# A change to a kernel

A Trainium2 kernel in raw Bass. Each change is traced through the code before it is run; then its result is given, and at the end why.

## The inputs

From the reference program:

~~~python
kernel_name = 'mk_dlrm_tower_d1_rec_r8_325c94'
~~~

The reference program's inputs, by name, type and shape:

~~~text
dense_ctx: float32 [2048, 16]
ids: int32 [2048, 40]
tbl_0: float32 [12500, 64]
tbl_1: float32 [1250, 64]
tbl_2: float32 [1250, 64]
tbl_3: float32 [125000, 64]
tbl_4: float32 [1250, 64]
tbl_5: float32 [12500, 64]
tbl_6: float32 [125000, 64]
tbl_7: float32 [1000, 64]
tbl_8: float32 [1000, 64]
tbl_9: float32 [125000, 64]
tbl_10: float32 [12500, 64]
tbl_11: float32 [1250, 64]
tbl_12: float32 [12500, 64]
tbl_13: float32 [1250, 64]
tbl_14: float32 [1000, 64]
tbl_15: float32 [1250, 64]
tbl_16: float32 [1250, 64]
tbl_17: float32 [1250, 64]
tbl_18: float32 [1250, 64]
tbl_19: float32 [1250, 64]
tbl_20: float32 [1000, 64]
tbl_21: float32 [1000, 64]
tbl_22: float32 [1250, 64]
tbl_23: float32 [1000, 64]
tbl_24: float32 [1250, 64]
tbl_25: float32 [12500, 64]
tbl_26: float32 [12500, 64]
tbl_27: float32 [1250, 64]
tbl_28: float32 [1250, 64]
tbl_29: float32 [12500, 64]
tbl_30: float32 [1250, 64]
tbl_31: float32 [1000, 64]
tbl_32: float32 [1000, 64]
tbl_33: float32 [1000, 64]
tbl_34: float32 [1000, 64]
tbl_35: float32 [1250, 64]
tbl_36: float32 [1250, 64]
tbl_37: float32 [1000, 64]
tbl_38: float32 [1000, 64]
tbl_39: float32 [1250, 64]
W_top1: float32 [796, 512]
b_top1: float32 [512]
W_top2: float32 [512, 256]
b_top2: float32 [256]
W_top3: float32 [256, 1]
L0_rec_W: float32 [780, 64, 64]
~~~

## The kernel

This version passes the check below.

~~~python
import concourse.bass as bass
import concourse.mybir as mybir
import numpy as np
from contextlib import ExitStack
B, F, D, DENSE = 2048, 40, 64, 16
N1, N2 = 512, 256
P128 = 128
GROUPS = 2
GB = B // GROUPS
HALF = 512
CHUNKS = GB // HALF
TILES = GB // P128
PAIRS = F // 2
def block_list():
    out = []
    for k in reversed(range(PAIRS)):
        for i in (2 * k + 1, 2 * k):
            out += [(i, jp) for jp in range(PAIRS - 1, k, -1)]
        out.append((2 * k, k))
    return out
BLOCKS = block_list()
NB = len(BLOCKS)
QUADS = NB // 4
ZQ = 16
ZT = -(-QUADS // ZQ)
DENSE_ROW = 16
W_COLS = 2 * D
LOAD_BLOCKS = 8
FIELDS = F - 1
START = {}
for _n, (_i, _jp) in enumerate(BLOCKS):
    START.setdefault(_i, _n)
COUNT = {i: sum(1 for a, _ in BLOCKS if a == i) for i in START}
def z_place(n, half):
    q, strip = n // 4, n % 4
    return 32 * strip + 2 * (q % ZQ) + half, q // ZQ
U_SLOTS, P_SLOTS, WF_SLOTS, WQ_SLOTS = 3, 8, 2, 3
MLP_STEPS = N1 // P128 + N2 // P128 + 1
def tr_at(r):
    return (r - 1) ** 2 if r >= 2 else -6 + 2 * r
def pe_order():
    steps = []
    for g in range(GROUPS):
        for r in range(PAIRS):
            at = tr_at(r)
            steps.append((g * NB + at - 0.5, ("tr", g, r)))
        for n in range(NB):
            steps.append((g * NB + n, ("main", g, n)))
        for q in range(QUADS):
            at = g * NB + 4 * q + 5.2
            steps.append((min(at, g * NB + NB - 0.6), ("red", g, q)))
        for m in range(MLP_STEPS):
            steps.append((g * NB + NB - 0.55 + 0.001 * m, ("mlp", g, m)))
    return [s for _, s in sorted(steps, key=lambda x: x[0])]
PE_STEPS = pe_order()
U_USES = [s for s in PE_STEPS if s[0] != "red"]
U_AT = {s: k for k, s in enumerate(U_USES)}
def field_seq(g, f):
    return g * FIELDS + (FIELDS - 1 - f)
def hi_key(g, f):
    return g * NB - 2.0 if f == FIELDS - 1 else g * NB + START[f + 1] + min(0.5 * COUNT[f + 1], 3.0) + 0.1
def act_order():
    steps = []
    for g in range(GROUPS):
        for r in range(PAIRS):
            at = tr_at(r)
            steps.append((g * NB + at - 0.4, ("v", g, r)))
        for f in range(FIELDS):
            steps.append((hi_key(g, f), ("hi", g, f)))
        for q in range(QUADS):
            steps.append((g * NB + 4 * q - 8, ("wh", g, q)))
        for t in range(ZT):
            q = min(ZQ * (t + 1), QUADS) - 1
            steps.append((min(g * NB + 4 * q + 5.5, g * NB + NB - 0.58), ("z", g, t)))
        for m in range(MLP_STEPS):
            steps.append((g * NB + NB - 0.55 + 0.001 * m, ("mlp", g, m)))
    return [s for _, s in sorted(steps, key=lambda x: x[0])]
def dve_order():
    steps = []
    for g in range(GROUPS):
        for n in range(NB):
            steps.append((g * NB + n, ("mul", g, n)))
        for f in range(FIELDS):
            steps.append((hi_key(g, f) + 0.05, ("lo", g, f)))
    return [s for _, s in sorted(steps, key=lambda x: x[0])]
def sp_order():
    steps = []
    for g in range(GROUPS):
        for r in range(PAIRS):
            before = tr_at(r - 1) if r else -8
            steps.append((g * NB + max(before + 0.3, tr_at(r) - 8), ("nat", g, r)))
        for f in range(FIELDS):
            at = hi_key(g, f + 1) + 0.07 if f < FIELDS - 1 else g * NB - 2.1
            steps.append((at, ("dup", g, f)))
        for c in range(NB // LOAD_BLOCKS):
            steps.append((g * NB + LOAD_BLOCKS * c - 19, ("w", g, c)))
    return [s for _, s in sorted(steps, key=lambda x: x[0])]
AHEAD, PACE = 2.5, 3.9
def pool_order():
    total = GROUPS * PAIRS * TILES * 2
    steps, done = [], 0
    for w in range(GROUPS * QUADS):
        g, q = divmod(w, QUADS)
        pairs = min((4 * q + 3) ** 0.5 + AHEAD, PAIRS)
        need = min(total, max(int((g * PAIRS + pairs) * TILES * 2) + 4, int(PACE * w)))
        steps += [("gather", x) for x in range(done, need)]
        done = max(done, need)
        steps.append(("wl", w))
    return steps
STAGE_TILES = 4
UNIT = STAGE_TILES * 2
def build(nc, ids, tables, dense_t, w_blocks, w1, b1, w2, b2, w3, y):
    fp32, fp32r, i32 = mybir.dt.float32, mybir.dt.float32r, mybir.dt.int32
    ALU = mybir.AluOpType
    ACT = mybir.ActivationFunctionType
    emb = nc.dram_tensor("emb_scratch", [GROUPS, PAIRS, GB, P128], fp32, kind="Internal").ap()
    ctx = ExitStack()
    with ctx:
        def sb(name, shape, dt=fp32):
            return ctx.enter_context(nc.sbuf_tensor(name, shape, dt))
        def sem(name):
            return ctx.enter_context(nc.semaphore(name))
        V = sb("V", [P128, PAIRS, GB])
        dup = sb("dup", [P128, GB])
        hl = sb("hl", [P128, 2, GB], fp32r)
        wf = sb("wf", [P128, WF_SLOTS, LOAD_BLOCKS * W_COLS])
        wh = sb("wh", [P128, WQ_SLOTS, 4 * W_COLS], fp32r)
        wl = sb("wl", [P128, WQ_SLOTS, 4 * W_COLS], fp32r)
        P = sb("P", [P128, P_SLOTS, GB])
        z = sb("z", [P128, ZT, GB])
        w1s = sb("w1s", [P128, ZT, N1])
        w2s = sb("w2s", [P128, N1 // P128, N2])
        w3s = sb("w3s", [P128, N2 // P128])
        b1s = sb("b1s", [P128, N1 // P128])
        b2s = sb("b2s", [P128, N2 // P128])
        stage = sb("stage", [P128, 2, STAGE_TILES, P128])
        nat = sb("nat", [P128, TILES, P128])
        idx = sb("idx", [P128, GROUPS * TILES, F], i32)
        ident = sb("ident", [P128, P128])
        sel = sb("sel", [P128, 62])
        Ups = ctx.enter_context(nc.psum_tensor("Ups", [P128, U_SLOTS, GB], fp32))
        Zps = ctx.enter_context(nc.psum_tensor("Zps", [P128, GB], fp32))
        consts_loaded = sem("consts_loaded")
        idx_loaded = sem("idx_loaded")
        ident_zeroed = sem("ident_zeroed")
        ident_ready = sem("ident_ready")
        sel_zeroed = sem("sel_zeroed")
        sel_ready = sem("sel_ready")
        gathered = [sem("gathered0"), sem("gathered1")]
        emb_written = [sem("emb_written0"), sem("emb_written1")]
        nat_loaded = sem("nat_loaded")
        dup_loaded = sem("dup_loaded")
        wf_loaded = [sem("wf_loaded0"), sem("wf_loaded1")]
        dense_loaded = sem("dense_loaded")
        tr_done = sem("tr_done")
        main_done = sem("main_done")
        red_done = sem("red_done")
        mlp_done = sem("mlp_done")
        mul_done = sem("mul_done")
        lo_done = sem("lo_done")
        v_done = sem("v_done")
        hi_done = sem("hi_done")
        wh_done = sem("wh_done")
        z_done = sem("z_done")
        mlp_out = sem("mlp_out")
        wl_done = sem("wl_done")
        y_written = sem("y_written")
        block = ctx.enter_context(nc.Block())
        def wait(eng, s, value):
            if value > 0:
                eng.wait_ge(s, value)
        @block.sync
        def _(sp):
            sp.dma_start(idx[:, :, :], ids.rearrange("(t p) f -> p t f", p=P128)).then_inc(idx_loaded, 16)
            for dst, src in (
                (w1s[:, :, :], w1), (w2s[:, :, :], w2.rearrange("(k p) n -> p k n", p=P128)),
                (w3s[:, :], w3),
                (b1s[:, :], b1),
                (b2s[:, :], b2),
            ):
                sp.dma_start(dst, src).then_inc(consts_loaded, 16)
            for kind, g, x in sp_order():
                if kind == "w":
                    c = g * (NB // LOAD_BLOCKS) + x
                    wait(sp, wl_done, 2 * (c - 1))
                    wait(sp, wh_done, 2 * (c - 1))
                    for h in range(2):
                        sp.dma_start(wf[D * h:D * h + D, c % WF_SLOTS, :],
                                     w_blocks[:, x * LOAD_BLOCKS * W_COLS:(x + 1) * LOAD_BLOCKS * W_COLS]
                                     ).then_inc(wf_loaded[c % WF_SLOTS], 16)
                elif kind == "nat":
                    m = g * PAIRS + x
                    wait(sp, tr_done, m)
                    wait(sp, emb_written[0], 16 * (m + 1))
                    wait(sp, emb_written[1], 16 * (m + 1))
                    sp.dma_start(nat[:, :, :], emb[g, x].rearrange("(t p) c -> p t c", p=P128)
                                 ).then_inc(nat_loaded, 16)
                else:
                    s = field_seq(g, x)
                    wait(sp, lo_done, s)
                    wait(sp, v_done, g * PAIRS + PAIRS - x // 2)
                    for h in range(2):
                        sp.dma_start(dup[D * h:D * h + D, :],
                                     V[D * (x % 2):D * (x % 2) + D, x // 2, :]).then_inc(dup_loaded, 16)
            sp.wait_ge(y_written, 16 * GROUPS)
        @block.gpsimd
        def _(pool):
            pool.memset(ident[:, :], 0.0).then_inc(ident_zeroed, 1)
            pool.wait_ge(ident_zeroed, 1)
            pool.affine_select(out=ident[:, :], in_=ident[:, :], compare_op=ALU.not_equal, fill=1.0, base=0,
                               pattern=[[-1, P128]], channel_multiplier=1).then_inc(ident_ready, 1)
            pool.wait_ge(idx_loaded, 16)
            n_units = GROUPS * PAIRS * 2
            def write_out(u):
                g, rest = divmod(u, PAIRS * 2)
                r, h = divmod(rest, 2)
                pool.wait_ge(gathered[u % 2], 16 * UNIT * (u // 2 + 1))
                rows = slice(h * STAGE_TILES * P128, (h + 1) * STAGE_TILES * P128)
                pool.dma_start(emb[g, r, rows, :].rearrange("(t p) c -> p t c", p=P128), stage[:, u % 2, :, :]
                               ).then_inc(emb_written[u % 2], 16)
            for kind, x in pool_order():
                if kind == "gather":
                    u, k = divmod(x, UNIT)
                    g, rest = divmod(u, PAIRS * 2)
                    r, h = divmod(rest, 2)
                    t, f = k // 2, k % 2
                    if k == 0 and u >= 2:
                        pool.wait_ge(emb_written[u % 2], 16 * (u // 2))
                    field = 2 * (PAIRS - 1 - r) + f
                    tile = g * TILES + h * STAGE_TILES + t
                    pool.indirect_dma_start(
                        out=stage[:, u % 2, t, D * f:D * f + D], out_offset=None, in_=tables[field][:, :],
                        in_offset=bass.IndirectOffsetOnAxis(ap=idx[:, tile, field:field + 1], axis=0),
                    ).then_inc(gathered[u % 2], 16)
                    if k == 3 and u >= 1:
                        write_out(u - 1)
                    if u == n_units - 1 and k == UNIT - 1:
                        write_out(u)
                else:
                    c = x // 2
                    pool.wait_ge(wf_loaded[c % WF_SLOTS], 32 * (c // WF_SLOTS + 1))
                    pool.wait_ge(wh_done, x + 1)
                    wait(pool, main_done, 4 * (x - WQ_SLOTS + 1))
                    half = slice((x % 2) * 4 * W_COLS, (x % 2 + 1) * 4 * W_COLS)
                    pool.tensor_tensor(wl[:, x % WQ_SLOTS, :], wf[:, c % WF_SLOTS, half], wh[:, x % WQ_SLOTS, :],
                                       ALU.subtract).then_inc(wl_done, 1)
        @block.scalar
        def _(act):
            act.wait_ge(consts_loaded, 16 * 5)
            for kind, g, x in act_order():
                if kind == "v":
                    slot = U_AT[("tr", g, x)] % U_SLOTS
                    act.wait_ge(tr_done, g * PAIRS + x + 1)
                    if g:
                        act.wait_ge(mul_done, (g - 1) * NB + NB - PAIRS + x + 1)
                    act.copy(V[:, PAIRS - 1 - x, :], Ups[:, slot, :]).then_inc(v_done, 1)
                elif kind == "hi":
                    s = field_seq(g, x)
                    act.wait_ge(dup_loaded, 32 * (s + 1))
                    if s >= 2:
                        g2, f2 = divmod(s - 2, FIELDS)
                        f2 = FIELDS - 1 - f2
                        act.wait_ge(main_done, g2 * NB + START[f2] + COUNT[f2])
                    act.copy(hl[:, s % 2, :], dup[:, :]).then_inc(hi_done, 1)
                elif kind == "wh":
                    w = g * QUADS + x
                    c = w // 2
                    act.wait_ge(wf_loaded[c % WF_SLOTS], 32 * (c // WF_SLOTS + 1))
                    wait(act, main_done, 4 * (w - WQ_SLOTS + 1))
                    wait(act, wl_done, w - WQ_SLOTS + 1)
                    half = slice((w % 2) * 4 * W_COLS, (w % 2 + 1) * 4 * W_COLS)
                    act.copy(wh[:, w % WQ_SLOTS, :], wf[:, c % WF_SLOTS, half]).then_inc(wh_done, 1)
                elif kind == "z":
                    act.wait_ge(red_done, g * QUADS + min(ZQ * (x + 1), QUADS))
                    act.copy(z[:, x, :], Zps[:, :]).then_inc(z_done, 1)
                    if x == ZT - 1:
                        act.wait_ge(z_done, (g + 1) * ZT)
                        act.dma_start(z[DENSE_ROW:DENSE_ROW + DENSE, x, :],
                                      dense_t[:, g * GB:(g + 1) * GB]).then_inc(dense_loaded, 16)
                else:
                    slot = U_AT[("mlp", g, x)] % U_SLOTS
                    act.wait_ge(mlp_done, g * MLP_STEPS + x + 1)
                    if x < 4:
                        act.activation(P[:, x, :], Ups[:, slot, :], ACT.Relu, bias=b1s[:, x:x + 1]
                                       ).then_inc(mlp_out, 1)
                    elif x < 6:
                        act.activation(P[:, x, :], Ups[:, slot, :], ACT.Relu, bias=b2s[:, x - 4:x - 3]
                                       ).then_inc(mlp_out, 1)
                    else:
                        act.copy(P[0:1, 6, :], Ups[0:1, slot, :]).then_inc(mlp_out, 1)
                        act.wait_ge(mlp_out, (g + 1) * MLP_STEPS)
                        act.dma_start(y[g * GB:(g + 1) * GB, :].rearrange("n o -> o n"), P[0:1, 6, :]
                                      ).then_inc(y_written, 16)
        @block.vector
        def _(dve):
            dve.memset(sel[:, :], 0.0).then_inc(sel_zeroed, 1)
            dve.wait_ge(sel_zeroed, 1)
            dve.memset(sel[0:D, 30:31], 1.0).then_inc(sel_ready, 1)
            dve.memset(sel[D:P128, 31:32], 1.0).then_inc(sel_ready, 1)
            for kind, g, x in dve_order():
                if kind == "mul":
                    n = g * NB + x
                    slot = U_AT[("main", g, x)] % U_SLOTS
                    dve.wait_ge(main_done, n + 1)
                    dve.wait_ge(v_done, g * PAIRS + PAIRS - BLOCKS[x][1])
                    wait(dve, red_done, (n - P_SLOTS) // 4 + 1)
                    if g and x < P_SLOTS:
                        dve.wait_ge(y_written, 16 * g)
                        dve.wait_ge(mlp_done, MLP_STEPS * g)
                    dve.tensor_tensor(P[:, n % P_SLOTS, :], Ups[:, slot, :], V[:, BLOCKS[x][1], :], ALU.mult
                                      ).then_inc(mul_done, 1)
                else:
                    s = field_seq(g, x)
                    dve.wait_ge(hi_done, s + 1)
                    dve.tensor_tensor(hl[D:P128, s % 2, :], dup[D:P128, :], hl[D:P128, s % 2, :], ALU.subtract
                                      ).then_inc(lo_done, 1)
        @block.tensor
        def _(pe):
            pe.wait_ge(ident_ready, 1)
            pe.wait_ge(sel_ready, 2)
            pe.wait_ge(consts_loaded, 16 * 5)
            def wait_slot(step):
                k = U_AT[step] - U_SLOTS
                if k < 0:
                    return
                kind, g, x = U_USES[k]
                if kind == "main":
                    pe.wait_ge(mul_done, g * NB + x + 1)
                elif kind == "tr":
                    pe.wait_ge(v_done, g * PAIRS + x + 1)
                else:
                    pe.wait_ge(mlp_out, g * MLP_STEPS + x + 1)
            for step in PE_STEPS:
                kind, g, x = step
                if kind != "red":
                    wait_slot(step)
                    slot = U_AT[step] % U_SLOTS
                if kind == "tr":
                    m = g * PAIRS + x
                    pe.wait_ge(nat_loaded, 16 * (m + 1))
                    for t in range(TILES):
                        last = pe.transpose(Ups[:, slot, P128 * t:P128 * (t + 1)], nat[:, t, :], ident[:, :])
                    last.then_inc(tr_done, 1)
                elif kind == "main":
                    i = BLOCKS[x][0]
                    w, s = g * QUADS + x // 4, field_seq(g, i)
                    pe.wait_ge(wh_done, w + 1)
                    pe.wait_ge(wl_done, w + 1)
                    pe.wait_ge(lo_done, s + 1)
                    cols = slice((x % 4) * W_COLS, (x % 4 + 1) * W_COLS)
                    for c in range(CHUNKS):
                        out = Ups[:, slot, HALF * c:HALF * (c + 1)]
                        v = hl[:, s % 2, HALF * c:HALF * (c + 1)]
                        pe.matmul(out, wh[:, w % WQ_SLOTS, cols], v, start=True, stop=False)
                        last = pe.matmul(out, wl[:, w % WQ_SLOTS, cols], v, start=False, stop=True)
                    last.then_inc(main_done, 1)
                elif kind == "red":
                    q = x % ZQ
                    pe.wait_ge(mul_done, g * NB + 4 * x + 4)
                    if q == 0:
                        wait(pe, z_done, g * ZT + x // ZQ)
                    for c in range(CHUNKS):
                        for strip in range(4):
                            n = g * NB + 4 * x + strip
                            last = pe.matmul(Zps[32 * strip:32 * strip + 32, HALF * c:HALF * (c + 1)],
                                             sel[:, 30 - 2 * q:62 - 2 * q],
                                             P[:, n % P_SLOTS, HALF * c:HALF * (c + 1)],
                                             start=q == 0, stop=q == ZQ - 1 or x == QUADS - 1)
                    last.then_inc(red_done, 1)
                elif x < 4:
                    pe.wait_ge(z_done, (g + 1) * ZT)
                    pe.wait_ge(dense_loaded, 16 * (g + 1))
                    for c in range(CHUNKS):
                        for k in range(ZT):
                            last = pe.matmul(Ups[:, slot, HALF * c:HALF * (c + 1)],
                                             w1s[:, k, P128 * x:P128 * (x + 1)], z[:, k, HALF * c:HALF * (c + 1)],
                                             start=k == 0, stop=k == ZT - 1)
                    last.then_inc(mlp_done, 1)
                elif x < 6:
                    pe.wait_ge(mlp_out, g * MLP_STEPS + 4)
                    m = x - 4
                    for c in range(CHUNKS):
                        for k in range(4):
                            last = pe.matmul(Ups[:, slot, HALF * c:HALF * (c + 1)],
                                             w2s[:, k, P128 * m:P128 * (m + 1)], P[:, k, HALF * c:HALF * (c + 1)],
                                             start=k == 0, stop=k == 3)
                    last.then_inc(mlp_done, 1)
                else:
                    pe.wait_ge(mlp_out, g * MLP_STEPS + 6)
                    for c in range(CHUNKS):
                        for k in range(2):
                            last = pe.matmul(Ups[0:1, slot, HALF * c:HALF * (c + 1)], w3s[:, k:k + 1],
                                             P[:, 4 + k, HALF * c:HALF * (c + 1)], start=k == 0, stop=k == 1)
                    last.then_inc(mlp_done, 1)
def kernel(**inputs):
    import concourse.bacc as bacc
    from concourse.bass_utils import run_bass_kernel_spmd
    W = np.asarray(inputs["L0_rec_W"])
    first = {}
    for i in range(F):
        first[i] = sum(F - 1 - a for a in range(i))
    wb = np.zeros((D, NB, 2, D), W.dtype)
    for n, (i, jp) in enumerate(BLOCKS):
        for half in range(2):
            j = 2 * jp + half
            if j > i:
                wb[:, n, half, :] = W[first[i] + j - i - 1]
    W1 = np.asarray(inputs["W_top1"])
    w1 = np.zeros((P128, ZT, N1), W1.dtype)
    for n, (i, jp) in enumerate(BLOCKS):
        for half in range(2):
            j = 2 * jp + half
            if j > i:
                row, tile = z_place(n, half)
                w1[row, tile] = W1[first[i] + j - i - 1]
    pairs = F * (F - 1) // 2
    w1[DENSE_ROW:DENSE_ROW + DENSE, ZT - 1] = W1[pairs:]
    arrays = {
        "ids": np.ascontiguousarray(inputs["ids"]),
        "dense_t": np.ascontiguousarray(np.asarray(inputs["dense_ctx"]).T),
        "w_blocks": wb.reshape(D, NB * W_COLS),
        "w1": w1,
        "b1": np.ascontiguousarray(np.asarray(inputs["b_top1"]).reshape(-1, P128).T),
        "w2": np.ascontiguousarray(inputs["W_top2"]),
        "b2": np.ascontiguousarray(np.asarray(inputs["b_top2"]).reshape(-1, P128).T),
        "w3": np.ascontiguousarray(np.asarray(inputs["W_top3"]).reshape(-1, P128).T),
    }
    for f in range(F):
        arrays[f"tbl_{f}"] = np.ascontiguousarray(inputs[f"tbl_{f}"])
    nc = bacc.Bacc("TRN2", target_bir_lowering=False, num_devices=1)
    t = {k: nc.dram_tensor(k, a.shape, mybir.dt.from_np(a.dtype), kind="ExternalInput").ap()
         for k, a in arrays.items()}
    y = nc.dram_tensor("y", [B, 1], mybir.dt.float32, kind="ExternalOutput").ap()
    build(nc, t["ids"], [t[f"tbl_{f}"] for f in range(F)], t["dense_t"], t["w_blocks"], t["w1"], t["b1"],
          t["w2"], t["b2"], t["w3"], y)
    r = run_bass_kernel_spmd(nc, [arrays], core_ids=[0])
    return r.results[0]["y"]
~~~

## The check

Each version is built for the chip and then run in the instruction-level simulator with its race detector on. The run must end, and the outputs must be finite and agree with the reference within bounds. A version can fail by a data race, a semaphore race, a deadlock, NaN or inf, wrong values, a read of memory that it has not written, or a refusal by the build. The simulator fills memory that was never written with NaN and refuses most reads of bytes that still belong to an earlier tile. The race detector takes semaphore waits and drains, with what follows from them, as order. Queue order serves between TensorE's matmuls and transposes, except in the row-tile case below; on another engine it does not order a compute instruction's write after an earlier compute instruction's read, whatever the distance. It also counts as data races, when nothing orders them, two engines on one PSUM bank and 32-partition quadrant, reads included; two matmuls from different row tiles of one tiling mode into one bank and quadrant; and two Pool instructions in which different Q7 cores both read or both write the same 16 partitions, the cores being counted from each operand's start partition. A wait on an engine's compute instruction covers its earlier compute instructions. Most reads of SBUF or PSUM bytes last written under another tensor's name are refused, padding included.

## Change 1, to the kernel above

~~~diff
--- before.py
+++ after.py
@@ -58,7 +58,9 @@
 def field_seq(g, f):
     return g * FIELDS + (FIELDS - 1 - f)
 def hi_key(g, f):
-    return g * NB - 2.0 if f == FIELDS - 1 else g * NB + START[f + 1] + min(0.5 * COUNT[f + 1], 3.0) + 0.1
+    if f >= FIELDS - 2 and (g or f == FIELDS - 1):
+        return g * NB - 0.57 + 0.001 * (FIELDS - 1 - f)
+    return g * NB + START[f + 1] + min(0.5 * COUNT[f + 1], 3.0) + 0.1
 def act_order():
     steps = []
     for g in range(GROUPS):
@@ -68,7 +70,8 @@
         for f in range(FIELDS):
             steps.append((hi_key(g, f), ("hi", g, f)))
         for q in range(QUADS):
-            steps.append((g * NB + 4 * q - 8, ("wh", g, q)))
+            first = g == 0 and q < WQ_SLOTS
+            steps.append((-20 + q if first else g * NB + 4 * q - 8, ("wh", g, q)))
         for t in range(ZT):
             q = min(ZQ * (t + 1), QUADS) - 1
             steps.append((min(g * NB + 4 * q + 5.5, g * NB + NB - 0.58), ("z", g, t)))
@@ -81,7 +84,7 @@
         for n in range(NB):
             steps.append((g * NB + n, ("mul", g, n)))
         for f in range(FIELDS):
-            steps.append((hi_key(g, f) + 0.05, ("lo", g, f)))
+            steps.append((max(hi_key(g, f) + 0.05, g * NB - 0.01), ("lo", g, f)))
     return [s for _, s in sorted(steps, key=lambda x: x[0])]
 def sp_order():
     steps = []
@@ -90,16 +93,17 @@
             before = tr_at(r - 1) if r else -8
             steps.append((g * NB + max(before + 0.3, tr_at(r) - 8), ("nat", g, r)))
         for f in range(FIELDS):
-            at = hi_key(g, f + 1) + 0.07 if f < FIELDS - 1 else g * NB - 2.1
-            steps.append((at, ("dup", g, f)))
+            ahead = min(f + 2, FIELDS - 1)
+            steps.append((max(hi_key(g, ahead) + 0.07, tr_at(PAIRS - 1 - f // 2) + g * NB), ("dup", g, f)))
         for c in range(NB // LOAD_BLOCKS):
-            steps.append((g * NB + LOAD_BLOCKS * c - 19, ("w", g, c)))
+            at = g * NB + LOAD_BLOCKS * c - 19
+            steps.append((min(at, -18) if g == 0 and c < 2 else at, ("w", g, c)))
     return [s for _, s in sorted(steps, key=lambda x: x[0])]
 AHEAD, PACE = 2.5, 3.9
 def pool_order():
     total = GROUPS * PAIRS * TILES * 2
-    steps, done = [], 0
-    for w in range(GROUPS * QUADS):
+    steps, done = [("wl", w) for w in range(WQ_SLOTS)], 0
+    for w in range(WQ_SLOTS, GROUPS * QUADS):
         g, q = divmod(w, QUADS)
         pairs = min((4 * q + 3) ** 0.5 + AHEAD, PAIRS)
         need = min(total, max(int((g * PAIRS + pairs) * TILES * 2) + 4, int(PACE * w)))
@@ -121,7 +125,7 @@
         def sem(name):
             return ctx.enter_context(nc.semaphore(name))
         V = sb("V", [P128, PAIRS, GB])
-        dup = sb("dup", [P128, GB])
+        dup = sb("dup", [P128, 2, GB])
         hl = sb("hl", [P128, 2, GB], fp32r)
         wf = sb("wf", [P128, WF_SLOTS, LOAD_BLOCKS * W_COLS])
         wh = sb("wh", [P128, WQ_SLOTS, 4 * W_COLS], fp32r)
@@ -149,7 +153,7 @@
         gathered = [sem("gathered0"), sem("gathered1")]
         emb_written = [sem("emb_written0"), sem("emb_written1")]
         nat_loaded = sem("nat_loaded")
-        dup_loaded = sem("dup_loaded")
+        dup_loaded = [sem("dup_loaded0"), sem("dup_loaded1")]
         wf_loaded = [sem("wf_loaded0"), sem("wf_loaded1")]
         dense_loaded = sem("dense_loaded")
         tr_done = sem("tr_done")
@@ -197,11 +201,11 @@
                                  ).then_inc(nat_loaded, 16)
                 else:
                     s = field_seq(g, x)
-                    wait(sp, lo_done, s)
+                    wait(sp, lo_done, s - 1)
                     wait(sp, v_done, g * PAIRS + PAIRS - x // 2)
                     for h in range(2):
-                        sp.dma_start(dup[D * h:D * h + D, :],
-                                     V[D * (x % 2):D * (x % 2) + D, x // 2, :]).then_inc(dup_loaded, 16)
+                        sp.dma_start(dup[D * h:D * h + D, s % 2, :],
+                                     V[D * (x % 2):D * (x % 2) + D, x // 2, :]).then_inc(dup_loaded[s % 2], 16)
             sp.wait_ge(y_written, 16 * GROUPS)
         @block.gpsimd
         def _(pool):
@@ -256,12 +260,12 @@
                     act.copy(V[:, PAIRS - 1 - x, :], Ups[:, slot, :]).then_inc(v_done, 1)
                 elif kind == "hi":
                     s = field_seq(g, x)
-                    act.wait_ge(dup_loaded, 32 * (s + 1))
+                    act.wait_ge(dup_loaded[s % 2], 32 * (s // 2 + 1))
                     if s >= 2:
                         g2, f2 = divmod(s - 2, FIELDS)
                         f2 = FIELDS - 1 - f2
                         act.wait_ge(main_done, g2 * NB + START[f2] + COUNT[f2])
-                    act.copy(hl[:, s % 2, :], dup[:, :]).then_inc(hi_done, 1)
+                    act.copy(hl[:, s % 2, :], dup[:, s % 2, :]).then_inc(hi_done, 1)
                 elif kind == "wh":
                     w = g * QUADS + x
                     c = w // 2
@@ -312,7 +316,7 @@
                 else:
                     s = field_seq(g, x)
                     dve.wait_ge(hi_done, s + 1)
-                    dve.tensor_tensor(hl[D:P128, s % 2, :], dup[D:P128, :], hl[D:P128, s % 2, :], ALU.subtract
+                    dve.tensor_tensor(hl[D:P128, s % 2, :], dup[D:P128, s % 2, :], hl[D:P128, s % 2, :], ALU.subtract
                                       ).then_inc(lo_done, 1)
         @block.tensor
         def _(pe):
@@ -368,27 +372,31 @@
                                              start=q == 0, stop=q == ZQ - 1 or x == QUADS - 1)
                     last.then_inc(red_done, 1)
                 elif x < 4:
-                    pe.wait_ge(z_done, (g + 1) * ZT)
-                    pe.wait_ge(dense_loaded, 16 * (g + 1))
                     for c in range(CHUNKS):
                         for k in range(ZT):
+                            if x == 0 and c == 0 and k >= ZT - 2:
+                                pe.wait_ge(z_done, g * ZT + k + 1)
+                            if x == 0 and c == 0 and k == ZT - 1:
+                                pe.wait_ge(dense_loaded, 16 * (g + 1))
                             last = pe.matmul(Ups[:, slot, HALF * c:HALF * (c + 1)],
                                              w1s[:, k, P128 * x:P128 * (x + 1)], z[:, k, HALF * c:HALF * (c + 1)],
                                              start=k == 0, stop=k == ZT - 1)
                     last.then_inc(mlp_done, 1)
                 elif x < 6:
-                    pe.wait_ge(mlp_out, g * MLP_STEPS + 4)
                     m = x - 4
                     for c in range(CHUNKS):
                         for k in range(4):
+                            if x == 4 and c == 0:
+                                pe.wait_ge(mlp_out, g * MLP_STEPS + k + 1)
                             last = pe.matmul(Ups[:, slot, HALF * c:HALF * (c + 1)],
                                              w2s[:, k, P128 * m:P128 * (m + 1)], P[:, k, HALF * c:HALF * (c + 1)],
                                              start=k == 0, stop=k == 3)
                     last.then_inc(mlp_done, 1)
                 else:
-                    pe.wait_ge(mlp_out, g * MLP_STEPS + 6)
                     for c in range(CHUNKS):
                         for k in range(2):
+                            if c == 0:
+                                pe.wait_ge(mlp_out, g * MLP_STEPS + 5 + k)
                             last = pe.matmul(Ups[0:1, slot, HALF * c:HALF * (c + 1)], w3s[:, k:k + 1],
                                              P[:, 4 + k, HALF * c:HALF * (c + 1)], start=k == 0, stop=k == 1)
                     last.then_inc(mlp_done, 1)
~~~

### Trace

1. Hunks in order.
- `hi_key`: field 38 (both groups) and field 37 (group 1) get keys near `g*NB - 0.57`.
- `act_order`: the first three "wh" steps get keys -20, -19, -18.
- `dve_order`: "lo" keys get a floor of `g*NB - 0.01`.
- `sp_order`: the "dup" key now uses `ahead = min(f + 2, FIELDS - 1)` and a floor from `tr_at`. The first two "w" loads move to -18 or earlier.
- `pool_order`: three "wl" steps come before any gather.
- `dup` gets two slots, and `dup_loaded` becomes a pair of semaphores. The SP wait on `lo_done` drops from `s` to `s - 1`.
- The "hi" and "lo" steps index `dup[:, s % 2]`.
- PE mlp steps: the waits on `z_done`, `dense_loaded` and `mlp_out` move inside the k loops.

2. Constants. Block k contributes 2(19-k)+1 entries, so NB = 400, QUADS = 100 and ZT = 7. BLOCKS begins (38,19), (37,19), (36,19), (36,18), (35,19). Hence START[38]=0, START[37]=1, START[36]=2, START[35]=4, with counts 1, 1, 2, 2. `field_seq(0, f)` is 38 - f: field 38 is s=0, field 37 is s=1, field 36 is s=2.

3. Early weight loads. SP loads chunk c=0 at key min(-19,-18) = -19 and c=1 at -18, and `2 * (c - 1)` is at most 0, so neither waits. ACT wh 0, 1, 2 wait for `wf_loaded[0]` 32, 32 and `wf_loaded[1]` 32. Pool wl 0..2 wait for `wh_done` 1..3; their `main_done` targets are 4*(x-2), at most 0. SP chunk c=2 at key -3 waits for `wl_done` 2 and `wh_done` 2, both supplied by those steps. No cycle arises here.

4. First transposes. SP issues nat r=0 at -7.7, r=1 at -5.7 and r=2 at -3.7. PE transposes 0 and 1 have keys -6.5 and -4.5, and ACT v steps have -6.4 and -4.4. nat r=2 waits for `tr_done` 2, which PE reaches. Pool gathers follow the three wl steps and need only `idx_loaded` plus their own semaphores. So `v_done` reaches 2.

5. Are the "dup" steps on SP still issued in the order s = 0, 1, 2? Group 0 keys:
- f=38: ahead = min(40,38) = 38; `hi_key(0,38) + 0.07` = -0.57 + 0.07 = -0.50; floor tr_at(0) = -6. Key -0.50.
- f=37: ahead = 38; same expression, -0.50; floor tr_at(1) = -4. Key -0.50.
- f=36: ahead = 38; -0.50; floor tr_at(19-18) = -4. Key -0.50.
- f=35: ahead = 37; hi_key = 0 + 0.5 + 0.1 = 0.6; floor tr_at(2) = 1. Key 1.

Three keys are equal, and they come from the identical floating-point expression, so rounding cannot separate them.

6. How is the tie resolved? `return [s for _, s in sorted(steps, key=lambda x: x[0])]` compares the number only, and Python's sort is stable. The entries are appended by `for f in range(FIELDS)`, ascending. The issue order is therefore f=36, f=37, f=38, that is s=2, s=1, s=0. In the kernel before the change the keys were -2.1 for f=38, -1.93 for f=37 and 0.67 for f=36, so they were distinct and in order.

7. Running SP at f=36. s=2; `wait(sp, lo_done, s - 1)` is a wait for `lo_done >= 1`. The value is above 0, so the wait is really issued. The only increments of `lo_done` are on DVE's `lo` steps.
- DVE's first lo in group 0 is f=38 (key max(-0.52,-0.01) = -0.01; f=37 is at 0.65). It waits for `hi_done` 1.
- ACT's first hi is f=38 (key -0.57; f=37 is at 0.6). It waits for `dup_loaded[0] >= 32 * (0 // 2 + 1)` = 32.
- `dup_loaded[0]` is raised only by dup DMAs with even s: s=2, which sits behind the blocked wait, and s=0, which SP places two steps later.

SP waits for DVE, DVE for ACT, and ACT for SP. The cycle is closed, and no timing can open it.

8. Could another instruction raise these semaphores? `lo_done` is incremented at one place, `hi_done` at one place and `dup_loaded` at one place. No other source exists. PE main 0 waits for `lo_done` 1 too, so it stops as well.

9. The same tie in group 1: the three keys are 399.5, so s=41 (waiting for `lo_done` 40) comes before s=40 and s=39. That would block again. On DVE, lo keys for f=37 and f=38 are both max(…, 399.99) = 399.99, so f=37 (s=40) is placed before f=38 (s=39). PE's wait for `lo_done` 40 would then be met by the wrong subtract while `hl` slot 1 is still to be written. That is a data race, but it lies behind the group 0 stop.

10. Moved PE waits. For z, the k=5 matmul waits for `z_done` g*7+6, which covers tiles 0..5, and k=6 waits for g*7+7 and for the dense DMA. Matmuls k=0..4 carry no new wait. PE had waited on `z_done` g*7+6 at the red step with x=96 (`g * ZT + x // ZQ`), so those tiles are covered. For the second layer, each k waits for `mlp_out` k+1 in x=4, c=0, and later loops inherit that. The third layer waits for 5 and 6 before its reads. These close.

11. Space. `dup` grows by 4096 bytes per partition. The sum in bytes per partition: V 81920, dup 8192, hl 8192, wf 8192, wh and wl 6144 each, P 32768, z 28672, w1s 14336, w2s 4096, stage 4096, nat 4096, idx 16*40*4 = 2560, ident 512, sel 248, w3s, b1s and b2s 8+16+8 = 32. Total 210200, against about 208 KiB = 212992. It fits by about 2600 bytes; padding of the small tensors to 32 bytes would not consume that.

12. Does any race come before the stop? Up to it, chunk c=2 overwrites `wf` slot 0 only after `wl_done` 2 and `wh_done` 2. The transposes use Ups slots 0 and 1, and a third at key 0.5 sits behind main 0. ACT copies each slot after `tr_done`. Nothing unordered shows.

13. Weighing. The group 0 cycle is certain on every schedule and is met before the first main matmul. The group 1 order faults come later. The forecast is a deadlock: SP is expected to stop at the dup of field 36 on `lo_done >= 1`.

Verdict before the run: it deadlocks (chance of passing: 2 in 100).

### Result

The version deadlocked.

~~~text
DeadlockException: Deadlock detected!
simulate(): machine quiescent with 17 timeline(s) still parked — deadlock:
  Core 0: DVE waits for ACT, ACT waits for SP, SP waits for DVE.
  Core 0: DVE is stuck at I-5087 (TensorTensor, kernel.py:319): hi_done (Sem123) is 0 and must be >= 1. ACT I-3901 (TensorCopy, kernel.py:268) would add 1, but ACT is stuck at it; 77 more instructions would add to it.
  Core 0: ACT is stuck at I-3901 (TensorCopy, kernel.py:268): dup_loaded0 (Sem111) is 0 and must be >= 32. SP I-79 (DMACopy, kernel.py:207) would add 16, but comes 1 instructio
~~~

## Trying a fix

Steps 5 to 7 found it: SP I-79, the copy one instruction behind SP's blocked wait, fits field 36's dup, so `dup_loaded0` stays 0 at ACT I-3901 and `hi_done` 0 at DVE I-5087. Ties must follow `field_seq`; step 9's "lo" tie needs that too.

~~~diff
--- before.py
+++ after.py
@@ -84,5 +84,5 @@
         for n in range(NB):
             steps.append((g * NB + n, ("mul", g, n)))
-        for f in range(FIELDS):
+        for f in reversed(range(FIELDS)):
             steps.append((max(hi_key(g, f) + 0.05, g * NB - 0.01), ("lo", g, f)))
     return [s for _, s in sorted(steps, key=lambda x: x[0])]
@@ -93,5 +93,5 @@
             before = tr_at(r - 1) if r else -8
             steps.append((g * NB + max(before + 0.3, tr_at(r) - 8), ("nat", g, r)))
-        for f in range(FIELDS):
+        for f in reversed(range(FIELDS)):
             ahead = min(f + 2, FIELDS - 1)
             steps.append((max(hi_key(g, ahead) + 0.07, tr_at(PAIRS - 1 - f // 2) + g * NB), ("dup", g, f)))
~~~

The stable sort now keeps tied steps in descending field order, so dup issues s=0, 1, 2 and 39, 40, 41, and "lo" runs s=39 before 40. The remaining risk is the group boundary: ACT's hi of field 38 at 399.43 waits for a dup keyed 399.50. SP's earlier steps depend only on earlier ACT steps, and `lo_done` 40 comes after mul 399, so no cycle is expected. Space is unchanged. Chance of passing: 90 in 100.

The patched version passed the check.

The pass confirms that the cycle is gone and bears out the forecast of none at the group boundary (the patched version was not run on a chip). SP's steps ahead of that dup wait for PE, Pool and DVE as well as ACT, and none of those waits needs a later ACT step. The pass does not test the two hunks apart, nor the inferred reading of I-79 as field 36's dup. The patch cures the fault: it adds no wait, changes only the order of tied steps, and gives up no part of the change. The "hi" loop needs no mending, since its keys are distinct.

## Why change 1 failed

The deciding rule comes from the code: each queue takes its steps in program order, so a step that waits for a count which needs a later step of its own queue never starts. Before the change, distinct "dup" keys kept the order of `field_seq` whatever order the loop appended. The order is fixed when the program is built, so a chip would hang too (not run).

The trace in hindsight. The forecast of the trace was right, and by the real cause. Steps 5 to 7 decided it, and they hold. Step 9's second fault, the `lo` keys of fields 37 and 38 tied at 399.99 in group 1, was hidden behind the hang and did not show in a run. The patched version lacks it, because its reversed loop puts field 38 first. The space sum of 210200 bytes recounts; this build reached the simulator, so it fitted.

To carry over. When a change clamps or floors the sort keys that set a queue's issue order, compute the keys of all items that the clamp or floor reaches and look for ties. A stable sort falls back to append order, which here ran opposite to the order the semaphore counts assume.
